# Splitting the last output projection into two token tiles, each summed and stored on its own at the end of the attention phase

A Trainium2 kernel in raw Bass, reviewed for correctness before it was run.

## The reference

~~~python
import numpy as np
import jax
import jax.numpy as jnp
def _softmax(x, axis=-1):
    return jax.nn.softmax(x, axis=axis)
def _gelu(x):
    return jax.nn.gelu(x, approximate=True)
def _silu(x):
    return jax.nn.silu(x)
def _sigmoid(x):
    return jax.nn.sigmoid(x)
def _layernorm(x, axis=-1, eps=1e-05):
    m = jnp.mean(x, axis=axis, keepdims=True)
    v = jnp.var(x, axis=axis, keepdims=True)
    return (x - m) / jnp.sqrt(v + eps)
def _scatter_add(tgt, idx, src, axis=0):
    return tgt.at[idx].add(src)
def _segment_sum(src, seg, n):
    return jax.ops.segment_sum(src, seg, n)
kernel_name = 'mk_prb_d1_jaxref_r8_d067e6'
def setup_inputs(seed: int=0):
    np.random.seed(seed)
    _w = jnp.asarray
    def _L0_attn_setup():
        import jax, jax.numpy as jnp
        import numpy as np
        N_HEADS = 16
        D_HEAD = 128
        D_MODEL = 256
        MAXLEN = 256
        key = jax.random.key(seed)
        ks = jax.random.split(key, 9)
        b, t = (2, 256)
        hd = N_HEADS * D_HEAD
        init = 0.02
        return {'x': jax.random.normal(ks[0], (b, t, D_MODEL), dtype=jnp.float32), 'Wq': jax.random.normal(ks[1], (D_MODEL, hd), dtype=jnp.float32) * init, 'bq': jnp.zeros((hd,), dtype=jnp.float32), 'Wk': jax.random.normal(ks[2], (D_MODEL, hd), dtype=jnp.float32) * init, 'bk': jnp.zeros((hd,), dtype=jnp.float32), 'Wv': jax.random.normal(ks[3], (D_MODEL, hd), dtype=jnp.float32) * init, 'bv': jnp.zeros((hd,), dtype=jnp.float32), 'Wo': jax.random.normal(ks[4], (hd, D_MODEL), dtype=jnp.float32) * init, 'bo': jnp.zeros((D_MODEL,), dtype=jnp.float32)}
    _L0_attn_in = _L0_attn_setup()
    def _L0_ffn_setup():
        import jax, jax.numpy as jnp
        import numpy as np
        BLOCK_SIZE = 32
        HIDDEN_SIZE = 256
        MLP_DIM = 2048
        NVFP4_LUT = jnp.array([0.0, 0.5, 1.0, 1.5, 2.0, 3.0, 4.0, 6.0, 0.0, -0.5, -1.0, -1.5, -2.0, -3.0, -4.0, -6.0], dtype=jnp.float32)
        def dequant_nvfp4(W_packed, scales, block=BLOCK_SIZE):
            N = W_packed.shape[0]
            low = W_packed & 15
            high = W_packed >> 4 & 15
            idx = jnp.stack([low, high], axis=-1).reshape(N, -1)
            vals = NVFP4_LUT[idx]
            K = vals.shape[1]
            vals = vals.reshape(N, K // block, block) * scales[:, :, None]
            return vals.reshape(N, K)
        key = jax.random.key(seed)
        ks = jax.random.split(key, 7)
        x = jax.random.normal(ks[0], (4, 32, HIDDEN_SIZE), dtype=jnp.float32)
        gate_W_packed = jax.random.randint(ks[1], (MLP_DIM, HIDDEN_SIZE // 2), 0, 32, dtype=jnp.int32)
        gate_scales = jax.random.uniform(ks[2], (MLP_DIM, HIDDEN_SIZE // BLOCK_SIZE), dtype=jnp.float32) * 0.1 + 0.001
        up_W_packed = jax.random.randint(ks[3], (MLP_DIM, HIDDEN_SIZE // 2), 0, 32, dtype=jnp.int32)
        up_scales = jax.random.uniform(ks[4], (MLP_DIM, HIDDEN_SIZE // BLOCK_SIZE), dtype=jnp.float32) * 0.1 + 0.001
        down_W_packed = jax.random.randint(ks[5], (HIDDEN_SIZE, MLP_DIM // 2), 0, 32, dtype=jnp.int32)
        down_scales = jax.random.uniform(ks[6], (HIDDEN_SIZE, MLP_DIM // BLOCK_SIZE), dtype=jnp.float32) * 0.1 + 0.001
        return {'x': x, 'gate_W_packed': gate_W_packed, 'gate_scales': gate_scales, 'up_W_packed': up_W_packed, 'up_scales': up_scales, 'down_W_packed': down_W_packed, 'down_scales': down_scales}
    _L0_ffn_in = _L0_ffn_setup()
    _d = {'L0_attn_x': _L0_attn_in['x'], 'L0_attn_Wq': _L0_attn_in['Wq'], 'L0_attn_bq': _L0_attn_in['bq'], 'L0_attn_Wk': _L0_attn_in['Wk'], 'L0_attn_bk': _L0_attn_in['bk'], 'L0_attn_Wv': _L0_attn_in['Wv'], 'L0_attn_bv': _L0_attn_in['bv'], 'L0_attn_Wo': _L0_attn_in['Wo'], 'L0_attn_bo': _L0_attn_in['bo'], 'L0_ffn_gate_W_packed': _L0_ffn_in['gate_W_packed'], 'L0_ffn_gate_scales': _L0_ffn_in['gate_scales'], 'L0_ffn_up_W_packed': _L0_ffn_in['up_W_packed'], 'L0_ffn_up_scales': _L0_ffn_in['up_scales'], 'L0_ffn_down_W_packed': _L0_ffn_in['down_W_packed'], 'L0_ffn_down_scales': _L0_ffn_in['down_scales']}
    _x0 = _d['L0_attn_x']
    _d['L0_attn_x'] = jax.random.normal(jax.random.fold_in(jax.random.key(seed), 1), (2, 1024, 256), dtype=_x0.dtype)
    del _x0
    return _d
def reference(L0_attn_x, L0_attn_Wq, L0_attn_bq, L0_attn_Wk, L0_attn_bk, L0_attn_Wv, L0_attn_bv, L0_attn_Wo, L0_attn_bo, L0_ffn_gate_W_packed, L0_ffn_gate_scales, L0_ffn_up_W_packed, L0_ffn_up_scales, L0_ffn_down_W_packed, L0_ffn_down_scales):
    def _L0_attn_ref(x, Wq, bq, Wk, bk, Wv, bv, Wo, bo):
        import jax, jax.numpy as jnp
        import numpy as np
        N_HEADS = 16
        D_HEAD = 128
        D_MODEL = 256
        MAXLEN = 256
        b, t, _ = x.shape
        h, dh = (N_HEADS, D_HEAD)
        scale = 1.0 / np.sqrt(dh).astype(np.float32)
        q = (x @ Wq + bq).reshape(b, h, t, dh)
        k = (x @ Wk + bk).reshape(b, t, h, dh).transpose(0, 2, 3, 1)
        v = (x @ Wv + bv).reshape(b, t, h, dh).transpose(0, 2, 1, 3)
        logits = jnp.einsum('bhtd,bhds->bhts', q, k) * scale
        mask = jnp.triu(jnp.full((t, t), -jnp.inf, dtype=x.dtype), k=1)
        weights = jax.nn.softmax(logits + mask, axis=-1)
        out = jnp.einsum('bhts,bhsd->bhtd', weights, v)
        out = out.transpose(0, 2, 1, 3).reshape(b, t, h * dh)
        return out @ Wo + bo
    def _L0_ffn_ref(x, gate_W_packed, gate_scales, up_W_packed, up_scales, down_W_packed, down_scales):
        import jax, jax.numpy as jnp
        import numpy as np
        BLOCK_SIZE = 32
        HIDDEN_SIZE = 256
        MLP_DIM = 2048
        NVFP4_LUT = jnp.array([0.0, 0.5, 1.0, 1.5, 2.0, 3.0, 4.0, 6.0, 0.0, -0.5, -1.0, -1.5, -2.0, -3.0, -4.0, -6.0], dtype=jnp.float32)
        def dequant_nvfp4(W_packed, scales, block=BLOCK_SIZE):
            N = W_packed.shape[0]
            low = W_packed & 15
            high = W_packed >> 4 & 15
            idx = jnp.stack([low, high], axis=-1).reshape(N, -1)
            vals = NVFP4_LUT[idx]
            K = vals.shape[1]
            vals = vals.reshape(N, K // block, block) * scales[:, :, None]
            return vals.reshape(N, K)
        B, S, H = x.shape
        xt = x.reshape(B * S, H)
        Wg = dequant_nvfp4(gate_W_packed, gate_scales)
        Wu = dequant_nvfp4(up_W_packed, up_scales)
        Wd = dequant_nvfp4(down_W_packed, down_scales)
        gate = jnp.einsum('th,nh->tn', xt, Wg)
        up = jnp.einsum('th,nh->tn', xt, Wu)
        gelu = jnp.tanh(0.7978845608028654 * (gate + 0.044715 * gate ** 3)) * gate * 0.5 + gate * 0.5
        inter = gelu * up
        out = jnp.einsum('tn,hn->th', inter, Wd)
        return out.reshape(B, S, H)
    x = L0_attn_x
    xn = _layernorm(x, axis=-1)
    x = x + _L0_attn_ref(xn, L0_attn_Wq, L0_attn_bq, L0_attn_Wk, L0_attn_bk, L0_attn_Wv, L0_attn_bv, L0_attn_Wo, L0_attn_bo) + _L0_ffn_ref(xn, L0_ffn_gate_W_packed, L0_ffn_gate_scales, L0_ffn_up_W_packed, L0_ffn_up_scales, L0_ffn_down_W_packed, L0_ffn_down_scales)
    return x
_drawn_inputs = setup_inputs
def setup_inputs(seed=0):
    import zlib
    import numpy as np
    out = dict(_drawn_inputs(seed))
    spreads = {'L0_attn_bq': (0.0, 0.8),
     'L0_attn_bk': (0.0, 0.8),
     'L0_attn_bv': (0.0, 0.8),
     'L0_attn_bo': (0.0, 0.8)}
    factors = {'L0_attn_Wq': 8.0, 'L0_attn_Wk': 8.0, 'L0_attn_Wv': 8.0, 'L0_attn_Wo': 8.0}
    for name, (base, spread) in spreads.items():
        noise = np.random.default_rng([zlib.crc32(name.encode()), seed]).standard_normal(out[name].shape)
        drawn = base * np.exp(spread * noise) if base else spread * noise
        out[name] = jnp.asarray(drawn.astype(out[name].dtype))
    for name, factor in factors.items():
        out[name] = (out[name] * factor).astype(out[name].dtype)
    return out
~~~

## The kernel before

This version passed the check below.

Parts that the change does not touch are left out, as marked.

~~~python
from contextlib import ExitStack
import numpy as np
import concourse.bass as bass
from concourse import mybir
F32, F32R = mybir.dt.float32, mybir.dt.float32r
BF16, I32, F8 = mybir.dt.bfloat16, mybir.dt.int32, mybir.dt.float8e4
ACT = mybir.ActivationFunctionType
ALU = mybir.AluOpType
AX = mybir.AxisListType
P = 128
BATCH, SEQ, DM = 2, 1024, 256
TOK = BATCH * SEQ
HEADS, DH = 16, 128
FF = 2048
QBLOCK = 32
KC = DM // P
NT = TOK // P
N = 512
EPS = 1e-5
SCALE = float(np.float32(1.0) / np.sqrt(np.float32(DH)))
GELU_A, GELU_B = 0.7978845608028654, 0.044715
LOADS = 4
MASKED = -3.0e38
def flat(ap):
    return ap.rearrange("p a b -> p (a b)")
def split_matmul(nc, out, w_hi, w_lo, m_hi, m_lo, start, stop):
    nc.tensor.matmul(out, w_hi, m_hi, start=start, stop=False)
    nc.tensor.matmul(out, w_hi, m_lo, start=False, stop=False)
    return nc.tensor.matmul(out, w_lo, m_hi, start=False, stop=stop)
def wait(eng, sem, count):
    if count > 0:
        eng.wait_ge(sem, count)
def norm_and_ffn(nc, sh, d):
    pass
def attention(nc, sh, d, out):
    NH = BATCH * HEADS
    GROUP = N // (SEQ // HEADS)
    GROUPS = NH // GROUP
    TILES = SEQ // P
    QT = N // P
    LAG = 3
    NJ = FF // P
    TC = TOK // N
    STEPS = NJ * TC
    W6 = 6 * P
    PAIR = 2 * DM
# ... lines 47 to 50 left out
    S = [ps[:, 0:2, :], ps[:, 2:4, :]]
    O, M = ps[:, 4, :], ps[:, 7, :]
    T = [ps[:, 5, :], ps[:, 6, :]]
    D = [ps[:, 4, :], ps[:, 5, :]]
    WT = flat(ps[:, 6:8, :])[:, 0:W6]
    with ExitStack() as c:
        sb = lambda name, shape, dt: c.enter_context(nc.sbuf_tensor(name, shape, dt))
        sem = lambda name: c.enter_context(nc.semaphore(name))
# ... lines 59 to 71 left out
        with ExitStack() as early:
            eb = lambda name, shape, dt: early.enter_context(nc.sbuf_tensor(name, shape, dt))
# ... lines 74 to 95 left out
        ident_zeroed, ident_made, ident_b_made, consts_set, bq_scaled_done = (
            sem(s) for s in ("ident_zeroed", "ident_made", "ident_b_made", "consts_set", "bq_scaled_done"))
        stats_done, mean_done, eps_done, rstd_done, shift_done = (
            sem(s) for s in ("stats_done", "mean_done", "eps_done", "rstd_done", "shift_done"))
        first_rows_done, rows_done = sem("first_rows_done"), sem("rows_done")
        bo_wide_done, bo_t_done, bo_row_done, bo_added = (
            sem(s) for s in ("bo_wide_done", "bo_t_done", "bo_row_done", "bo_added"))
        xt_done, xt_hi_done, xt_lo_done = sem("xt_done"), sem("xt_hi_done"), sem("xt_lo_done")
        ints_done, codes_done, w_rows_done = sem("ints_done"), sem("codes_done"), sem("w_rows_done")
        wt_done, wt_hi_done, wt_lo_done = sem("wt_done"), sem("wt_hi_done"), sem("wt_lo_done")
        gu_done, sq_done, inner_done, th_done, gated_done, hid_done = (
            sem(s) for s in ("gu_done", "sq_done", "inner_done", "th_done", "gated_done", "hid_done"))
        hid_hi_done, hid_lo_done, down_done, acc_done = (
            sem(s) for s in ("hid_hi_done", "hid_lo_done", "down_done", "acc_done"))
        kv_loaded, wq_loaded = sh["kv_loaded"], sh["wq_loaded"]
        kv_hi_done, kv_lo_done = sh["kv_hi_done"], sh["kv_lo_done"]
        wo_loaded, vw_loaded, vw_hi_done, vw_lo_done = (
            sem(s) for s in ("wo_loaded", "vw_loaded", "vw_hi_done", "vw_lo_done"))
        wq_hi_done, wq_lo_done, qp_done, q_even_done, q_odd_done = (
            sem(s) for s in ("wq_hi_done", "wq_lo_done", "qp_done", "q_even_done", "q_odd_done"))
        wo_hi_done, wo_lo_done = sem("wo_hi_done"), sem("wo_lo_done")
        mask_zeroed, mask_made = sem("mask_zeroed"), sem("mask_made")
        q_hi_done, q_lo_done = sem("q_hi_done"), sem("q_lo_done")
        scores_done, max_done, exp_done, inv_done, probs_done = (
            sem(s) for s in ("scores_done", "max_done", "exp_done", "inv_done", "probs_done"))
        pt_done, pt_hi_done, pt_lo_done = sem("pt_done"), sem("pt_hi_done"), sem("pt_lo_done")
        pv_done, o_hi_done, o_lo_done = sem("pv_done"), sem("o_hi_done"), sem("o_lo_done")
        job_done, job_hi_done, job_lo_done = sem("job_done"), sem("job_hi_done"), sem("job_lo_done")
        out_stored = sem("out_stored")
        block = c.enter_context(nc.Block())
        FIRST, EARLY, LATE = range(3)
        EVEN = {0: {EARLY: "K0"}, 1: {FIRST: "K1"}, 2: {EARLY: "O0a"}, 3: {LATE: "O0b"}, 4: {EARLY: "V0", LATE: "V1"},
                6: {FIRST: "O1a"}, 7: {FIRST: "O1b"}}
        ODD = {0: {EARLY: "V2"}, 1: {FIRST: "K1"}, 2: {EARLY: "V3"}, 3: {LATE: "O0a"}, 4: {EARLY: "O0b", LATE: "K0"},
               6: {FIRST: "O1a"}, 7: {FIRST: "O1b"}}
        JOBS = {h: ODD if h % 2 else EVEN for h in range(NH)}
        JOBS[0] = {0: {EARLY: "V0"}, 1: {EARLY: "K1"}, 4: {EARLY: "V1"}, 5: {EARLY: "V2"}, 6: {EARLY: "K0"}, 7: {EARLY: "V3"}}
        JOBS[1] = {i: row for i, row in ODD.items() if i not in (0, 2)}
        JOBS[NH - 2] = {**EVEN, 5: {EARLY: "K1+"}, 6: {EARLY: "O1a"}, 7: {EARLY: "O1b"}}
        JOBS[NH - 1] = {0: {EARLY: "V2"}, 1: {FIRST: "V3"}, 2: {FIRST: "O0a", EARLY: "O0b"}, 4: {FIRST: "O1a"}, 5: {FIRST: "O1b"}}
        END = [("O", NH - 1, 1, 0), ("O", NH - 1, 1, 1), ("O", NH - 1, 0, 1), ("O", NH - 1, 0, 0)]
        PV_AT = {0: ((0, "left"),), 3: ((1, "left"),), 4: ((1, "right"),)}
        PV_AT_LAST = {0: ((0, "left"),), 2: ((1, "left"), (1, "right"))}
        Q_AFTER = {1: (0, 1), 2: (2, 3), 4: (4, 5), 5: (6, 7)}
        W_FIRST = {1: (0, 1), 3: (2, 3)}
        LAST_TILES = (4, 5, 6, 7, 1, 2, 3, 0)
        TAIL = {STEPS - 2: ("K", 0, 0)}
        X_AFTER_Q = {2: 1, 6: 2}
        W_AFTER_Q = {3: 0, 5: 1}
        ROWS_AT = {0: (4, 5), 1: (6, 7), 4: (8, 9), 5: (10, 11), 6: (12, 13), 7: (14, 15)}
        STATS_AT, SHIFT_AT = {2: 2, 4: 3}, {0: 1, 3: 2, 5: 3}
        INTS_AT = {0: (1, 0), 1: (1, 2), 5: (2, 0), 6: (2, 2)}
        CODES_AT, CODE_ROWS_AT, RSTDS_AT = {0: 0, 2: 1, 7: 2}, {1: 0, 4: 1}, {2: 2, 4: 3}
        X_AFTER_F = {0: 3}
        BO_WIDE_AT, BO_ROW_AT = 9, 12
        ADD_BIAS_AT = {10 * g + 13 + part: (g, part) for g in range(TC) for part in range(4)}
# ... lines 152 to 160 left out
        ORDER = [TAIL[k] for k in sorted(TAIL)]
# ... lines 162 to 197 left out
        TURNS = [("Q", 0, u) for u in range(8)] + [("F", k, 0) for k in range(STEPS)]
# ... lines 199 to 207 left out
        halves_at = lambda k: (((k - 3) // 2, 0) if k % 2 else ((k - 4) // 2, 1)) if k >= 3 else None
        v_view = lambda tile, j: tile[:, :, 2 * j:2 * j + 2, :]
        def pt_blocks(tile, i, ch):
            first, stride, blocks = pt_first(i, ch), pt_stride(i, ch), min(QT, i + 1 - ch * QT)
            return tile[:, first:first + stride * (blocks - 1) + 1:stride, :]
        def pt_keys(tile, m, b):
            i = max(QT * m, b)
            first = pt_first(i, b // QT) + pt_stride(i, b // QT) * (b % QT)
            return flat(tile[:, first:first + QT * (m + 1) - i, :])
        bank_a = bank_of("S", NH - 1, tile_of(NH - 1, TILES - 1))
        bank_b = bank_of("S", NH - 1, tile_of(NH - 1, TILES - 2))
        O_LAST = [bank_a[:, 1, :], bank_b[:, 1, :]]
        elsewhere = {("K", 0, 1): T[1], ("V", 0, 1): O, ("K", 1, 0): O, END[1]: bank_b[:, 0, :], END[3]: bank_a[:, 0, :]}
        o_bank = lambda h, half, part: O_LAST[part] if half == 0 and h + 1 == NH else O
        bank_for = lambda job: elsewhere.get(job, M)
        as_v = lambda bank: bank.rearrange("p (t a k) -> p a t k", t=2, a=2)
        def freed_by(job):
            if job in (END[1], END[3], ("K", 0, 1), ("V", 0, 1)):
                return 0
            return max((nth[other] for other in ORDER[:nth[job] - 1] if (other in elsewhere) == (job in elsewhere)), default=0)
        xt_bank = lambda b: 4 + b % KC
        x_tiles = d["x"].rearrange("(t p) k -> p t k", p=P)
        kv_cols = lambda name, first, width: d[name].rearrange("(c p) n -> p c n", p=P)[:, :, first:first + width]
        @block.sync
        def _(sp):
            def load_x(tiles, arrived):
                sp.dma_start(rows_acc[:, tiles, :], x_tiles[:, tiles, :]).then_inc(arrived, 16)
            def load_raw(j):
                wait(sp, ints_done, j - 1)
                slot = j % 2
                dst = raw[:, slot, :]
                rows, cols = slice(j * P, (j + 1) * P), slice(j * P // 2, (j + 1) * P // 2)
                sp.dma_start(dst[:, 0:P], d["gate"][rows, :]).then_inc(raw_in[slot], 16)
                sp.dma_start(dst[:, P:2 * P], d["up"][rows, :]).then_inc(raw_in[slot], 16)
                sp.dma_start(dst[:, 2 * P:3 * P].rearrange("p (c k) -> p c k", c=2),
                             d["down"].rearrange("(c p) k -> p c k", p=P)[:, :, cols]).then_inc(raw_in[slot], 16)
            def load_scales(first, last, arrived, parts):
                for part in parts:
                    if part < 2:
                        dst, src = scales[:, first:last, 8 * part:8 * part + 8], d[("gate_scales", "up_scales")[part]]
                        src = src.rearrange("(j p) b -> p j b", p=P)[:, first:last, :]
                    else:
                        h = part - 2
                        dst = scales[:, first:last, 16 + 4 * h:20 + 4 * h]
                        src = d["down_scales"][h * P:(h + 1) * P, :].rearrange("p (j b) -> p j b", b=4)[:, first:last, :]
                    sp.dma_start(dst, src).then_inc(arrived, 16)
            def load_q_block(n):
                wait(sp, wq_lo_done, n - LOADS + 1)
                sp.dma_start(wq_in[:, n % LOADS, :, :], kv_cols("wq", n % HEADS * DH, DH)
                             ).then_inc(wq_loaded[n % LOADS], 16)
            def load_vw(pair):
                sp.wait_ge(kv_lo_done, pair + 1)
                for h in (2 * pair, 2 * pair + 1):
                    sp.dma_start(kv_in[:, :, h % 2 * DH:(h % 2 + 1) * DH], kv_cols("wv", h % HEADS * DH, DH)
                                 ).then_inc(vw_loaded, 16)
            def load_wo(h):
                wait(sp, wo_lo_done, h)
                rows = slice(h % HEADS * DH, (h % HEADS + 1) * DH)
                sp.dma_start(wo_in[:], d["wo"][rows, :]).then_inc(wo_loaded, 16)
            def load_kw(pair):
                wait(sp, vw_lo_done, pair)
                sp.dma_start(kv_in[:], kv_cols("wk", pair * 2 * DH % (HEADS * DH), 2 * DH)).then_inc(kv_loaded, 16)
            def store(b):
                for half, ab in ((0, 0), (0, 1), (1, 0), (1, 1)) if b == 0 else [job[2:] for job in END]:
                    g = b * (SEQ // P // 2) + 2 * half + ab
                    sp.wait_ge(job_lo_done, nth[("O", b * HEADS + HEADS - 1, half, ab)])
                    sp.dma_start(out.rearrange("(t p) k -> p t k", p=P)[:, 2 * g:2 * g + 2, :],
                                 rows_acc[:, 2 * g:2 * g + 2, :]).then_inc(out_stored, 16)
            load_x(slice(0, 2), x_in[0])
            load_q_block(0)
            load_x(slice(4, 8), x_in[2])
            load_q_block(2)
            load_q_block(3)
            load_raw(0)
            load_q_block(4)
            load_q_block(5)
            load_scales(0, 2, first_scales_in, range(4))
            load_x(slice(12, 16), x_in[4])
            load_raw(1)
            for n in range(6, HEADS):
                load_q_block(n)
                if n in (6, 8, 10, 12):
# ... lines 290 to 292 left out
            load_raw(3)
            sp.dma_start(bo_col[:], d["bo"]).then_inc(bo_in, 16)
            for name in ("bk", "bv"):
                sp.dma_start(sh[name][:], d[name]).then_inc(kv_bias_in, 16)
            for n in range(HEADS, HEADS + LOADS):
                load_q_block(n)
            for j in range(4, NJ):
                load_raw(j)
            load_kw(0)
            load_wo(0)
            load_vw(0)
            for h in range(NH):
                if h == HEADS + 2:
                    store(0)
                if new_group(h):
                    o = h // GROUP + 1
                    for n in range(o * HEADS + LOADS, min((o + 1) * HEADS + LOADS, GROUPS * HEADS)):
                        load_q_block(n)
                if h + 1 < NH:
                    load_wo(h + 1)
                if h % 2 and h + 1 < NH:
                    load_vw((h + 1) // 2)
                if h % 2 == 0 and h // 2 + 1 < NH // 2:
                    load_kw(h // 2 + 1)
            store(1)
            sp.wait_ge(out_stored, 16 * (NT // 2))
        @block.scalar
        def _(act):
            def wq_high(n):
                act.wait_ge(wq_loaded[n % LOADS], 16 * (n // LOADS + 1))
                wait(act, qp_done, n - LOADS + 1)
                nc.scalar.activation(flat(wq_hi[:, n % LOADS, :, :]), flat(wq_in[:, n % LOADS, :, :]), ACT.Copy
                                     ).then_inc(wq_hi_done, 1)
            def q_evacuate(o, u):
                n = 2 * u + 1
                if u == 0:
                    wait(act, q_lo_done, 2 * GROUP * o)
                act.wait_ge(qp_done, o * HEADS + n + 1)
                dst = q_all[:].rearrange("p m r c -> p (m r) c")[:, :, n:n + 1]
                nc.scalar.activation(dst.rearrange("p a b -> p (a b)"), bank_of("Q", o, u)[:, 1, :], ACT.Identity,
                                     bias=bq_scaled[:, n:n + 1], scale=SCALE).then_inc(q_odd_done, 1)
            def q_ahead(u):
                for n in (2 * u + 4, 2 * u + 5):
                    if n < HEADS:
                        wq_high(n)
            def row(t):
                g = t // 4
                act.wait_ge(shift_done, g + 1)
                wait(act, xt_done, KC * (g - 1))
                nc.scalar.activation(xn_rows[:, g % 2, t % 4, :], rows_acc[:, t, :], ACT.Identity, bias=shift[:, t:t + 1],
                                     scale=rstd[:, t:t + 1]).then_inc(rows_done, 1)
            def xn_high(g):
# ... lines 345 to 359 left out
            def vw_high(pair):
                act.wait_ge(vw_loaded, 32 * (pair + 1))
                if pair:
                    act.wait_ge(job_done, nth[("V", pair - 1, 3)])
                nc.scalar.activation(flat(vw_hi[:]), flat(kv_in[:]), ACT.Copy).then_inc(vw_hi_done, 1)
            def kw_high(pair):
                if pair:
                    act.wait_ge(job_done, nth[("K", 2 * pair - 1, 1)])
                act.wait_ge(kv_loaded, 16 * (pair + 1))
                nc.scalar.activation(flat(kv_hi[:]), flat(kv_in[:]), ACT.Copy).then_inc(kv_hi_done, 1)
            def evacuate(job):
                if job is None or job[0] == "O":
                    return
                act.wait_ge(job_done, nth[job])
                if job[0] == "K":
                    _, h, half = job
# ... lines 376 to 400 left out
            def exps(s):
                act.wait_ge(max_done, s + 1)
                row = probs(s, tile_at(s))
                nc.scalar.activation(row, row, ACT.Exp,
                                     bias=neg_max[:, s % 16:s % 16 + 1], scale=-1.0,
                                     accum_out=row_sum[:, s % 16:s % 16 + 1]).then_inc(exp_done, 1)
            act.dma_start(rows_acc[:, 2:4, :], x_tiles[:, 2:4, :]).then_inc(x_in[1], 16)
            act.dma_start(wq_in[:, 1, :, :], kv_cols("wq", DH, DH)).then_inc(wq_loaded[1], 16)
            act.dma_start(bq[:], d["bq"]).then_inc(bq_in, 16)
            act.dma_start(rows_acc[:, 8:12, :], x_tiles[:, 8:12, :]).then_inc(x_in[3], 16)
            wq_high(0)
            wq_high(1)
# ... lines 413 to 437 left out
            for k in range(STEPS):
# ... lines 439 to 451 left out
                if k == BO_ROW_AT:
                    act.wait_ge(bo_t_done, 1)
                    nc.scalar.activation(bo_row[:], M[:, 0:DM], ACT.Copy).then_inc(bo_row_done, 1)
                if k == STEPS - 8:
                    kw_high(0)
# ... lines 457 to 488 left out
                    q_split(h + 1, 0)
                if i == 6 and new_group(h):
                    q_split(h + 1, 0)
                if i == 3 and h + 2 == NH:
                    q_split(h + 1, 1)
                for m in o_after(h, i):
                    o_high(h - 1, m)
                for u in q_steps(h, i):
                    q_evacuate(h // GROUP + 1, u)
                    for n in (2 * u + 4, 2 * u + 5):
                        if n < HEADS:
                            wq_high((h + 1) // GROUP * HEADS + n)
            exps(NH * TILES - 1)
            pt_high(NH * TILES - 3)
            pt_high(NH * TILES - 2)
            pt_high(NH * TILES - 1)
            o_high(NH - 1, 1)
            o_high(NH - 1, 0)
        @block.gpsimd
        def _(pool):
            def low(dst, src, high, high_done, count, done):
                pool.wait_ge(high_done, count)
                nc.gpsimd.tensor_tensor(dst, src, high.bitcast(F32), ALU.subtract).then_inc(done, 1)
            def vw_low(pair):
                low(flat(vw_lo[:]), flat(kv_in[:]), flat(vw_hi[:]), vw_hi_done, pair + 1, vw_lo_done)
            def kw_low(pair):
                low(flat(kv_lo[:]), flat(kv_in[:]), flat(kv_hi[:]), kv_hi_done, pair + 1, kv_lo_done)
            def wq_low(n):
                slot = n % LOADS
                low(flat(wq_lo[:, slot, :, :]), flat(wq_in[:, slot, :, :]), flat(wq_hi[:, slot, :, :]), wq_hi_done, n + 1,
                    wq_lo_done)
            def q_low(h, half):
                rows = q_all[:, h % GROUP, half * 32:half * 32 + 32, :].rearrange("p r c -> p (r c)")
                low(q_of(h, half)[1], rows, q_of(h, half)[0], q_hi_done, q_count(h, half), q_lo_done)
            def rstds(g):
                pool.wait_ge(eps_done, g + 1)
                tiles = slice(4 * g, 4 * g + 4)
                nc.gpsimd.tensor_tensor(rstd[:, tiles], var_eps[:, tiles], minus_half[:, tiles], ALU.pow
                                        ).then_inc(rstd_done, 1)
            def make_codes(j):
                pool.wait_ge(ints_done, j + 1)
                wait(pool, w_rows_done, j)
                nc.gpsimd.tensor_tensor(codes[:], mag[:], sgn[:], ALU.add).then_inc(codes_done, 1)
            def make_rows(j):
                pool.wait_ge(codes_done, j + 1)
# ... lines 534 to 542 left out
            def add_bias(g, part):
                pool.wait_ge(bo_row_done, 1)
                pool.wait_ge(acc_done, half_no(g * (TC + 1) + TC, 1))
                row = rows_acc[:, 4 * g + part, :]
                nc.gpsimd.tensor_tensor(row, row, bo_row[:], ALU.add).then_inc(bo_added, 1)
            nc.gpsimd.memset(sh["ident_b"][:], 0.0).then_inc(sh["masks_zeroed"], 1)
            pool.wait_ge(sh["masks_zeroed"], 1)
# ... lines 550 to 624 left out
        def _(dve):
            def statistics(first, last):
                for t in range(first, last):
                    if t in (0, 2) or t >= 4 and t % 4 == 0:
                        dve.wait_ge(x_in[t // 2 if t < 4 else t // 4 + 1], 16)
                    nc.vector.bn_stats(stats[:, t, :], rows_acc[:, t, :]).then_inc(stats_done, 1)
            def variances(g):
                for t in range(4 * g, 4 * g + 4):
                    dve.wait_ge(stats_done, t + 1)
                    nc.vector.bn_aggr(mean_var[:, t, :], stats[:, t, :]).then_inc(mean_done, 1)
                dve.wait_ge(mean_done, 4 * g + 4)
                nc.vector.tensor_scalar(var_eps[:, 4 * g:4 * g + 4], mean_var[:, 4 * g:4 * g + 4, 1], EPS, None,
                                        ALU.add).then_inc(eps_done, 1)
            def shifts(g):
                dve.wait_ge(rstd_done, g + 1)
                tiles = slice(4 * g, 4 * g + 4)
                nc.vector.scalar_tensor_tensor(shift[:, tiles], mean_var[:, tiles, 0], -1.0, rstd[:, tiles], ALU.mult, ALU.mult
# ... lines 642 to 647 left out
            def xn_low(g):
                for b in (2 * g, 2 * g + 1):
                    ch = b % KC
                    dve.wait_ge(xt_hi_done, b + 1)
                    nc.vector.tensor_tensor(xn_lo[:, ch, g * N:(g + 1) * N], ps[:, xt_bank(b), :],
                                            xn_hi[:, ch, g * N:(g + 1) * N].bitcast(F32), ALU.subtract
                                            ).then_inc(xt_lo_done, 1)
            def integer(j, part):
                slot = j % 2
                if part == 0:
                    dve.wait_ge(raw_in[slot], j // 2 * 48 + 48)
                    wait(dve, codes_done, j)
                dst = mag if part < 2 else sgn
                pairs = dst[:].rearrange("p (k two) -> p k two", two=2)
# ... lines 662 to 670 left out
            def weights_low(j):
                dve.wait_ge(wt_hi_done, j + 1)
                nc.vector.tensor_tensor(w_lo[:, slot_of(j), :], WT, w_hi[:, slot_of(j), :].bitcast(F32), ALU.subtract
                                        ).then_inc(wt_lo_done, 1)
            def add_down(p, b):
                tc = p % TC
                if p == tc * (TC + 1) + 2 * TC:
                    dve.wait_ge(bo_added, 4 * tc + 4)
                dve.wait_ge(down_done, half_no(p, b))
                sums = flat_acc[:, (2 * tc + b) * PAIR:(2 * tc + b + 1) * PAIR]
                nc.vector.tensor_tensor(sums, D[b], sums, ALU.add).then_inc(acc_done, 1)
            def evacuate(job):
                if job is None:
                    return
                if job[0] == "K":
                    _, h, half = job
                    dve.wait_ge(job_hi_done, nth_hi[job])
                    k_hi, k_lo = k_of(h, half)
                    ins = nc.vector.scalar_tensor_tensor(k_lo, bank_for(job), bk[:, h % HEADS:h % HEADS + 1],
                                                         k_hi.bitcast(F32), ALU.add, ALU.subtract)
                elif job[0] == "V":
                    dve.wait_ge(job_hi_done, nth_hi[job])
                    ins = nc.vector.tensor_tensor(v_view(v_lo, job[2]), as_v(bank_for(job)),
                                                  v_view(v_hi, job[2]).bitcast(F32), ALU.subtract)
                else:
                    _, h, half, ab = job
                    dve.wait_ge(job_done, nth[job])
                    g = h // HEADS * (SEQ // P // 2) + 2 * half + ab
                    sums = flat_acc[:, g * PAIR:(g + 1) * PAIR]
                    ins = nc.vector.tensor_tensor(sums, bank_for(job), sums, ALU.add)
                ins.then_inc(job_lo_done, 1)
            def wq_low(n):
                dve.wait_ge(wq_hi_done, n + 1)
                slot = n % LOADS
                nc.vector.tensor_tensor(
                    flat(wq_lo[:, slot, :, :]), flat(wq_in[:, slot, :, :]), flat(wq_hi[:, slot, :, :]).bitcast(F32),
                    ALU.subtract).then_inc(wq_lo_done, 1)
            def q_evacuate(o, u):
                n = 2 * u
                dve.wait_ge(qp_done, o * HEADS + n + 1)
                dst = q_all[:].rearrange("p m r c -> p (m r) c")[:, :, n:n + 1]
                nc.vector.tensor_scalar(dst.rearrange("p a b -> p (a b)"), bank_of("Q", o, u)[:, 0, :], bq[:, n:n + 1],
                                        SCALE, ALU.add, ALU.mult).then_inc(q_even_done, 1)
            def q_step(o, u):
                if u == 0:
                    dve.wait_ge(q_lo_done, 2 * GROUP * o)
                    dve.wait_ge(wq_lo_done, o * HEADS + LOADS)
                q_evacuate(o, u)
                for n in (2 * u + 4, 2 * u + 5):
                    if n < HEADS:
                        wq_low(o * HEADS + n)
            def pt_low(s, ch):
                i = tile_at(s)
                at = chunk_no(s, ch)
                blocks = min(QT, i + 1 - ch * QT)
                dve.wait_ge(pt_hi_done, at + 1)
                nc.vector.tensor_tensor(
                    pt_blocks(pt_lo, i, ch), T[at % 2][:, 0:blocks * P].rearrange("p (a b) -> p a b", b=P),
                    pt_blocks(pt_hi, i, ch).bitcast(F32), ALU.subtract).then_inc(pt_lo_done, 1)
            def o_low(h, half):
                for part, cols in enumerate(o_parts(h, half)):
                    dve.wait_ge(o_hi_done, o_count(h, half, part))
                    hi, lo = (t[:, cols] for t in o_of(h, half))
                    nc.vector.scalar_tensor_tensor(lo, o_bank(h, half, part)[:, cols], bv[:, h % HEADS:h % HEADS + 1],
                                                   hi.bitcast(F32), ALU.add, ALU.subtract).then_inc(o_lo_done, 1)
            statistics(0, 4)
            variances(0)
# ... lines 738 to 742 left out
            for part in range(4):
                integer(0, part)
            dve.wait_ge(bq_in, 16)
            for u in range(8):
                q_evacuate(0, u)
# ... lines 748 to 761 left out
            for k in range(STEPS):
                at, (gate, up) = act_buf[:, k % 4, :], (bank_of("F", k, 0)[:, n, :] for n in range(2))
                if k == STEPS - 1:
                    add_down(*halves_at(k - 1))
                dve.wait_ge(sq_done, k + 1)
                nc.vector.scalar_tensor_tensor(at, at, 1.0, gate, ALU.add, ALU.mult).then_inc(inner_done, 1)
                if k and k < STEPS - 1 and halves_at(k - 1):
                    add_down(*halves_at(k - 1))
                dve.wait_ge(th_done, k + 1)
                nc.vector.scalar_tensor_tensor(at, at, 1.0, gate, ALU.add, ALU.mult).then_inc(gated_done, 1)
                dve.wait_ge(gated_done, k + 1)
                nc.vector.scalar_tensor_tensor(at, at, 0.5, up, ALU.mult, ALU.mult).then_inc(hid_done, 1)
                if k - 1 in X_AFTER_F:
                    xn_low(X_AFTER_F[k - 1])
                if 3 + k // 4 < NJ:
                    integer(3 + k // 4, k % 4)
                if k == BO_WIDE_AT:
                    dve.wait_ge(bo_in, 16)
                    for h in range(KC):
                        nc.vector.tensor_scalar(bo_wide[:, h, :], ident[:], 0.0, bo_col[:, h:h + 1], ALU.mult, ALU.add
# ... lines 782 to 784 left out
                if k == STEPS - 3:
                    dve.wait_ge(kv_bias_in, 32)
                evacuate(TAIL.get(k))
            add_down(*halves_at(STEPS - 1))
            add_down(*halves_at(STEPS))
            dve.wait_ge(mask_made, 1)
            for s in range(NH * TILES):
                h, i = divmod(s, TILES)
# ... lines 793 to 797 left out
                evacuate(job_of(h, i, FIRST))
                dve.wait_ge(scores_done, s + 1)
                tile, width = tile_of(h, i), (tile_of(h, i) + 1) * P
                nc.vector.tensor_tensor_reduce(
                    probs(s, tile), flat(bank_of("S", h, tile))[:, 0:width], mask_row[:, SEQ - width:SEQ],
                    -1.0, -MASKED, ALU.add, ALU.min, neg_max[:, s % 16:s % 16 + 1]).then_inc(max_done, 1)
                evacuate(job_of(h, i, EARLY))
                if s == 1:
                    add_down(*halves_at(STEPS + 1))
                    add_down(*halves_at(STEPS + 2))
                for m in o_after(h, i):
                    o_low(h - 1, m)
                for u in q_steps(h, i):
                    q_step(h // GROUP + 1, u)
            def pt_lows(s):
                for ch in range(banks_of(tile_at(s))):
                    pt_low(s, ch)
            end = NH * TILES
            pt_lows(end - 3)
            pt_lows(end - 2)
            pt_lows(end - 1)
            o_low(NH - 1, 1)
            o_low(NH - 1, 0)
            for job in END:
                evacuate(job)
        @block.tensor
        def _(pe):
            def bank_free(*turn):
                if place[turn] < 2:
                    return
                kind, a, b = TURNS[place[turn] - 2]
                if kind == "S":
                    pe.wait_ge(max_done, step_of(a, b) + 1)
                elif kind == "F":
                    pe.wait_ge(hid_done, a + 1)
                else:
                    pe.wait_ge(q_even_done, a * GROUP + b + 1)
                    pe.wait_ge(q_odd_done, a * GROUP + b + 1)
            def idle(products):
                for _ in range(products):
                    nc.tensor.matmul(M[:, 0:P], sh["ident_b"][:], sh["ident_b"][:], start=True, stop=True)
            def transpose_xn(g):
                wait(pe, xt_lo_done, KC * g)
                for t in range(4):
# ... lines 842 to 872 left out
            def down(p, b):
# ... lines 874 to 878 left out
                for t in range(2):
                    cols = slice((2 * b + t) * P, (2 * b + t + 1) * P)
                    for k in (2 * p, 2 * p + 1):
                        slot = slot_of(chunk_j(k))
                        last = split_matmul(nc, D[b][:, t * DM:(t + 1) * DM], hid_hi[:, k % 4, cols], hid_lo[:, k % 4, cols],
                                            w_hi[:, slot, 4 * P:W6], w_lo[:, slot, 4 * P:W6], k == 2 * p, k == 2 * p + 1)
                last.then_inc(down_done, 1)
            def project_k(h, half):
                pe.wait_ge(kv_lo_done, h // 2 + 1)
                first = h // HEADS * SEQ + half * N
                part, cols = slice(h % 2 * DH, (h % 2 + 1) * DH), slice(first, first + N)
                for ch in range(KC):
                    last = split_matmul(nc, bank_for(("K", h, half)), kv_hi[:, ch, part], kv_lo[:, ch, part], xn_hi[:, ch, cols],
                                        xn_lo[:, ch, cols], ch == 0, ch == KC - 1)
                return last
            def project_v(pair, j):
                pe.wait_ge(vw_lo_done, pair + 1)
                for t in range(2):
                    first = pair * 2 // HEADS * SEQ + (2 * j + t) * P
                    part = slice(first, first + P)
                    for ch in range(KC):
                        last = split_matmul(nc, bank_for(("V", pair, j))[:, t * 2 * DH:(t + 1) * 2 * DH], xn_hi[:, ch, part],
                                            xn_lo[:, ch, part], vw_hi[:, ch, :], vw_lo[:, ch, :], ch == 0, ch == KC - 1)
                return last
            def output(h, half, ab):
                pe.wait_ge(wo_lo_done, h + 1)
                pe.wait_ge(o_lo_done, o_count(h, half, 1 - ab))
                hi, lo = o_of(h, half)
                for t in range(2):
                    cols = slice((2 * ab + t) * P, (2 * ab + t + 1) * P)
                    last = split_matmul(nc, bank_for(("O", h, half, ab))[:, t * DM:(t + 1) * DM], hi[:, cols], lo[:, cols],
                                        wo_hi[:, h % 2, :], wo_lo[:, h % 2, :], True, True)
                return last
            def run(job):
                if job is None:
                    return
                wait(pe, job_lo_done, freed_by(job))
                last = {"K": project_k, "V": project_v, "O": output}[job[0]](*job[1:])
                last.then_inc(job_done, 1)
            def q_step(o, u):
                bank_free("Q", o, u)
                cols = slice(o * N, (o + 1) * N)
                for v in range(2):
                    n = o * HEADS + 2 * u + v
                    pe.wait_ge(wq_lo_done, n + 1)
                    for ch in range(KC):
                        last = split_matmul(nc, bank_of("Q", o, u)[:, v, :], wq_hi[:, n % LOADS, ch, :],
                                            wq_lo[:, n % LOADS, ch, :], xn_hi[:, ch, cols], xn_lo[:, ch, cols],
                                            ch == 0, ch == KC - 1)
                    last.then_inc(qp_done, 1)
            def first_q_step():
                for v in range(2):
                    pe.wait_ge(wq_lo_done, v + 1)
                    for ch in range(KC):
                        pe.wait_ge(xt_hi_done, ch + 1)
                        for w in (wq_hi, wq_lo):
                            nc.tensor.matmul(bank_of("Q", 0, 0)[:, v, :], w[:, v, ch, :], xn_hi[:, ch, 0:N],
# ... lines 936 to 1054 left out
def layer(nc, d, out):
    with ExitStack() as c:
        sb = lambda name, shape, dt: c.enter_context(nc.sbuf_tensor(name, shape, dt))
        sh = {
            "xn_hi": sb("xn_hi", [P, KC, TOK], F32R), "xn_lo": sb("xn_lo", [P, KC, TOK], F32R),
            "acc": sb("acc", [P, KC, TOK], F32), "ident": sb("ident", [P, P], F32),
            "ps": c.enter_context(nc.psum_tensor("ps", [P, 8, N], F32)),
        }
        sem = lambda name: c.enter_context(nc.semaphore(name))
# ... lines 1064 to 1073 left out
def kernel(**inputs):
# ... lines 1075 to 1086 left out
    for short, (name, shape) in names.items():
# ... lines 1088 to 1093 left out
        d[short] = nc.dram_tensor(f"in_{short}", a.shape, mybir.dt.from_np(a.dtype), kind="ExternalInput").ap()
    out = nc.dram_tensor("out", (TOK, DM), F32, kind="ExternalOutput").ap()
# ... lines 1096 to 1099 left out
~~~

## The change

The change shortens the tail of the kernel. The last output job, `END[3]`, covers two token tiles. Each tile now signals its own product, gets its own VectorE add into `rows_acc`, and is stored by its own DMA, one from the sync queue and one from the scalar queue. The first tile's sum and store can then proceed while the second tile is still being multiplied, and the final add and store are half as long.

~~~diff
--- before.py
+++ after.py
@@ -120,9 +120,9 @@
             sem(s) for s in ("scores_done", "max_done", "exp_done", "inv_done", "probs_done"))
         pt_done, pt_hi_done, pt_lo_done = sem("pt_done"), sem("pt_hi_done"), sem("pt_lo_done")
         pv_done, o_hi_done, o_lo_done = sem("pv_done"), sem("o_hi_done"), sem("o_lo_done")
         job_done, job_hi_done, job_lo_done = sem("job_done"), sem("job_hi_done"), sem("job_lo_done")
-        out_stored = sem("out_stored")
+        last_product_done, last_sum_done, out_stored = (sem(s) for s in ("last_product_done", "last_sum_done", "out_stored"))
         block = c.enter_context(nc.Block())
         FIRST, EARLY, LATE = range(3)
         EVEN = {0: {EARLY: "K0"}, 1: {FIRST: "K1"}, 2: {EARLY: "O0a"}, 3: {LATE: "O0b"}, 4: {EARLY: "V0", LATE: "V1"},
                 6: {FIRST: "O1a"}, 7: {FIRST: "O1b"}}
@@ -227,8 +227,12 @@
             return max((nth[other] for other in ORDER[:nth[job] - 1] if (other in elsewhere) == (job in elsewhere)), default=0)
         xt_bank = lambda b: 4 + b % KC
         x_tiles = d["x"].rearrange("(t p) k -> p t k", p=P)
         kv_cols = lambda name, first, width: d[name].rearrange("(c p) n -> p c n", p=P)[:, :, first:first + width]
+        def store_last(eng, t):
+            tile = SEQ // P + t
+            eng.wait_ge(last_sum_done, t + 1)
+            eng.dma_start(out.rearrange("(t p) k -> p t k", p=P)[:, tile, :], rows_acc[:, tile, :]).then_inc(out_stored, 16)
         @block.sync
         def _(sp):
             def load_x(tiles, arrived):
                 sp.dma_start(rows_acc[:, tiles, :], x_tiles[:, tiles, :]).then_inc(arrived, 16)
@@ -267,9 +271,9 @@
             def load_kw(pair):
                 wait(sp, vw_lo_done, pair)
                 sp.dma_start(kv_in[:], kv_cols("wk", pair * 2 * DH % (HEADS * DH), 2 * DH)).then_inc(kv_loaded, 16)
             def store(b):
-                for half, ab in ((0, 0), (0, 1), (1, 0), (1, 1)) if b == 0 else [job[2:] for job in END]:
+                for half, ab in ((0, 0), (0, 1), (1, 0), (1, 1)) if b == 0 else [job[2:] for job in END[:3]]:
                     g = b * (SEQ // P // 2) + 2 * half + ab
                     sp.wait_ge(job_lo_done, nth[("O", b * HEADS + HEADS - 1, half, ab)])
                     sp.dma_start(out.rearrange("(t p) k -> p t k", p=P)[:, 2 * g:2 * g + 2, :],
                                  rows_acc[:, 2 * g:2 * g + 2, :]).then_inc(out_stored, 16)
@@ -314,9 +318,10 @@
                     load_vw((h + 1) // 2)
                 if h % 2 == 0 and h // 2 + 1 < NH // 2:
                     load_kw(h // 2 + 1)
             store(1)
-            sp.wait_ge(out_stored, 16 * (NT // 2))
+            store_last(sp, 0)
+            sp.wait_ge(out_stored, 16 * (NT // 2 + 1))
         @block.scalar
         def _(act):
             def wq_high(n):
                 act.wait_ge(wq_loaded[n % LOADS], 16 * (n // LOADS + 1))
@@ -503,8 +508,9 @@
             pt_high(NH * TILES - 2)
             pt_high(NH * TILES - 1)
             o_high(NH - 1, 1)
             o_high(NH - 1, 0)
+            store_last(act, 1)
         @block.gpsimd
         def _(pool):
             def low(dst, src, high, high_done, count, done):
                 pool.wait_ge(high_done, count)
@@ -817,10 +823,14 @@
             pt_lows(end - 2)
             pt_lows(end - 1)
             o_low(NH - 1, 1)
             o_low(NH - 1, 0)
-            for job in END:
+            for job in END[:3]:
                 evacuate(job)
+            for t in range(2):
+                dve.wait_ge(last_product_done, t + 1)
+                row = rows_acc[:, SEQ // P + t, :]
+                nc.vector.tensor_tensor(row, bank_for(END[3])[:, t * DM:(t + 1) * DM], row, ALU.add).then_inc(last_sum_done, 1)
         @block.tensor
         def _(pe):
             def bank_free(*turn):
                 if place[turn] < 2:
@@ -907,15 +917,18 @@
                 for t in range(2):
                     cols = slice((2 * ab + t) * P, (2 * ab + t + 1) * P)
                     last = split_matmul(nc, bank_for(("O", h, half, ab))[:, t * DM:(t + 1) * DM], hi[:, cols], lo[:, cols],
                                         wo_hi[:, h % 2, :], wo_lo[:, h % 2, :], True, True)
+                    if (h, half, ab) == END[3][1:]:
+                        last.then_inc(last_product_done, 1)
                 return last
             def run(job):
                 if job is None:
                     return
                 wait(pe, job_lo_done, freed_by(job))
                 last = {"K": project_k, "V": project_v, "O": output}[job[0]](*job[1:])
-                last.then_inc(job_done, 1)
+                if job != END[3]:
+                    last.then_inc(job_done, 1)
             def q_step(o, u):
                 bank_free("Q", o, u)
                 cols = slice(o * N, (o + 1) * N)
                 for v in range(2):
~~~

## The check

The check is the build for the chip, then a run in the instruction-level simulator with its race detector on. The run must end, and the outputs must be finite and agree with the reference within bounds. The ways it can end:

A. it passes
B. a data race: two accesses to the same memory (SBUF, PSUM or DRAM) that nothing orders, a PSUM bank conflict among them
C. a semaphore race: a wait that different increments can meet, or an increment or clear that is not ordered with a wait and can change what the wait sees
D. deadlock or hang: instructions wait on each other for ever, whether the build finds the cycle, the simulator stops, or the run times out
E. NaN or inf turns up in an output or on the way
F. wrong values: finite, but they differ from the reference by more than the check allows
G. a read of memory that was never written or still holds another tile's data, or an access out of bounds
H. the build refuses the kernel: no space, an operand or instruction that the hardware rules do not allow, or a check of the builder such as low-precision accumulation
I. the chip stops the program with an error

## The review, before the run

**PSUM bank of the last job (least trusted).** `elsewhere` gives `END[3]` the view `bank_a[:, 0, :]`. That is 512 fp32 per partition, or 2 KiB, so exactly one bank. In `output`, tile t writes columns `t * DM:(t + 1) * DM`: 0–255 for t=0 and 256–511 for t=1, both in that bank and on all 128 partitions.

The new `last.then_inc(last_product_done, 1)` sits inside the t loop. After the third matmul of t=0 the semaphore is 1, and PE goes straight on to three more matmuls into columns 256–511. The only waits in `output` are at its top.

On VectorE, `dve.wait_ge(last_product_done, t + 1)` with t=0 passes at 1. The add then reads `bank_for(END[3])[:, 0:256]`. Nothing orders that read against PE's t=1 writes: PE does not wait for `last_sum_done`, and VectorE does not wait for count 2 before its first add.

The columns are disjoint, but the bank and quadrants are the same. The Trainium skill's PSUM page says a TensorE write beside a VectorE read in one bank and quadrant collides even at disjoint columns, and that guarding must be by bank rather than by address.

Before the change, `evacuate(END[3])` waited for `job_done`, which was raised after both tiles, so the bank was quiet. The visible code elsewhere keeps to one engine per bank. `Q` signals per bank, `D` and `T` are whole banks, and `O_LAST` puts the two early-released parts in `bank_a[:, 1, :]` and `bank_b[:, 1, :]`.

Could timing hide it? VectorE first finishes a 512-column add for `END[2]`, during which PE may get through much of `END[3]`. That is chance and not an order, so a detector that works from semaphores would still report it.

**Accumulation bits.** The t=1 start flag clears written-bits for the whole bank, but the t=0 group has already had its three products. The data stays, and the old version did the same. Safe.

**`job_done` / `job_lo_done`.** `run` skips the increment for `END[3]`, and VectorE evacuates only `END[:3]`. Assuming `END[3]` is last in `ORDER` (the lines that build it are partly hidden), no later `nth` shifts. `store(1)` waits only on the first three END jobs. `freed_by(END[3])` is 0, as before. Safe.

**One increment per instruction.** `run` does not add a second `then_inc` to the matmul that already carries `last_product_done`. The test `(h, half, ab) == END[3][1:]` matches only `(NH-1, 0, 0)`. Safe.

**`last_product_done`.** PE increments it twice, and VectorE waits for 1 and then 2. **`last_sum_done`.** VectorE increments it twice; SP waits for 1 and ACT for 2. Each wait has one set of increments that can meet it. Safe.

**`out_stored`.** `store(0)` makes 4 DMAs, `store(1)` makes 3, and `store_last` makes one each on SP and ACT. That is 9 × 16 = 144. The wait is `16 * (NT // 2 + 1)` = 16 × 9 = 144, which needs every DMA in full. Safe.

**Addresses.** The old `END[3]` had g = 4, so `flat_acc` columns 2048–2559, which are tiles 8 and 9. The new `SEQ // P + t` is 8 and 9. The PSUM half t matches tile 8+t, since `cols` for ab=0 is `t * P`. Values are right.

**`rows_acc` ordering.** The SP DMA reads tile 8 while VectorE updates tile 9; the bytes are disjoint and each store waits for its own sum. Earlier adds into these rows are ordered through PE, whose `END[2]` waits `job_lo_done` for `END[0]` before `END[3]` runs. Safe.

**Deadlock.** ACT reaches `store_last(act, 1)` after `o_high(NH - 1, 0)`, and nothing later on ACT is awaited. The chain PE → VectorE → DMA is acyclic.

**Build rules.** The add has one PSUM input and an SBUF output. The DMA is plain and HWDGE-issued, with two-dimensional patterns. Three extra-purpose semaphores are now used where there was one.

Chances: A 0.13, B 0.79, C 0.02, D 0.01, E 0.005, F 0.015, G 0.01, H 0.015, I 0.005.

Forecast: B

## The result

The version failed with a data race.

~~~text
PsumBankConflict: PSUM bank conflict (core 0): DVE READ(ps) and the earlier PE WRITE(ps) both use PSUM bank 2, partitions 0-31, and nothing orders them: the earlier instruction is PE instruction #7556 and engine DVE is only synchronized with PE instructions through #7553. Two engines may not access one 2048-byte PSUM bank within the same 32-partition quadrant at the same time, reads included and whether or not their bytes overlap (here partitions 0-127 on PE and 0-127 on DVE): the bank is one single-ported RAM per partition and the hardware does not arbitrate. On trn2 the NEFF runs to completion and NRT reports TRAINIUM_NC_ERROR_TYPE_PSUM_COLLISION (NRT_EXEC_COMPLETED_WITH_ERR, code 1004), a colliding read can return corrupted data and a colliding Activation or DVE write is mostly dropped; measured for every pairing of a PE write, an Activation read or write and a DVE read or write in one block, clean across quadrants and across banks. Order the two with a semaphore wait, or put them on different banks. (neuron-cc's scheduler fences such pairs, in a pass concourse does not run; Tile serializes the accesses to each PSUM bank.)
Prior Instruction I-17627 :  PE Matmult out=[dt.float32@ps_set+1280:[[4096, 128], [1, 256]]] in=[dt.float32r@wo_hi_set+256:[[512, 128], [1, 256]], dt.float32r@k_lo_right_set+128:[[512, 128], [1, 128]]] start_tensor_calc=False stop_tensor_calc=True tile_size=(128, 128) tile_position=(0, 0)  update:S[last_product_done]++1
Current Instruction I-7739 : DVE TensorTensor wait:S[last_product_done]>=1 out=[dt.float32@acc_set+2048:[[4096, 128], [1, 256]]] in=[dt.float32@ps_set+1024:[[4096, 128], [1, 256]], dt.float32@acc_set+2048:[[4096, 128], [1, 256]]] op=AluOpType.add  update:S[last_sum_done]++1
~~~

## The repair

A later version passed the same check. Against the failing version:

~~~diff
--- before.py
+++ after.py
@@ -212,18 +212,19 @@
             return tile[:, first:first + stride * (blocks - 1) + 1:stride, :]
         def pt_keys(tile, m, b):
             i = max(QT * m, b)
             first = pt_first(i, b // QT) + pt_stride(i, b // QT) * (b % QT)
             return flat(tile[:, first:first + QT * (m + 1) - i, :])
         bank_a = bank_of("S", NH - 1, tile_of(NH - 1, TILES - 1))
         bank_b = bank_of("S", NH - 1, tile_of(NH - 1, TILES - 2))
         O_LAST = [bank_a[:, 1, :], bank_b[:, 1, :]]
         elsewhere = {("K", 0, 1): T[1], ("V", 0, 1): O, ("K", 1, 0): O, END[1]: bank_b[:, 0, :], END[3]: bank_a[:, 0, :]}
+        LAST_BANKS = [bank_a[:, 0, :], T[0]]
         o_bank = lambda h, half, part: O_LAST[part] if half == 0 and h + 1 == NH else O
         bank_for = lambda job: elsewhere.get(job, M)
         as_v = lambda bank: bank.rearrange("p (t a k) -> p a t k", t=2, a=2)
         def freed_by(job):
             if job in (END[1], END[3], ("K", 0, 1), ("V", 0, 1)):
                 return 0
             return max((nth[other] for other in ORDER[:nth[job] - 1] if (other in elsewhere) == (job in elsewhere)), default=0)
         xt_bank = lambda b: 4 + b % KC
         x_tiles = d["x"].rearrange("(t p) k -> p t k", p=P)
@@ -823,19 +824,19 @@
             pt_lows(end - 2)
             pt_lows(end - 1)
             o_low(NH - 1, 1)
             o_low(NH - 1, 0)
             for job in END[:3]:
                 evacuate(job)
             for t in range(2):
                 dve.wait_ge(last_product_done, t + 1)
                 row = rows_acc[:, SEQ // P + t, :]
-                nc.vector.tensor_tensor(row, bank_for(END[3])[:, t * DM:(t + 1) * DM], row, ALU.add).then_inc(last_sum_done, 1)
+                nc.vector.tensor_tensor(row, LAST_BANKS[t][:, 0:DM], row, ALU.add).then_inc(last_sum_done, 1)
         @block.tensor
         def _(pe):
             def bank_free(*turn):
                 if place[turn] < 2:
                     return
                 kind, a, b = TURNS[place[turn] - 2]
                 if kind == "S":
                     pe.wait_ge(max_done, step_of(a, b) + 1)
                 elif kind == "F":
@@ -910,19 +911,22 @@
                         last = split_matmul(nc, bank_for(("V", pair, j))[:, t * 2 * DH:(t + 1) * 2 * DH], xn_hi[:, ch, part],
                                             xn_lo[:, ch, part], vw_hi[:, ch, :], vw_lo[:, ch, :], ch == 0, ch == KC - 1)
                 return last
             def output(h, half, ab):
                 pe.wait_ge(wo_lo_done, h + 1)
                 pe.wait_ge(o_lo_done, o_count(h, half, 1 - ab))
                 hi, lo = o_of(h, half)
                 for t in range(2):
                     cols = slice((2 * ab + t) * P, (2 * ab + t + 1) * P)
-                    last = split_matmul(nc, bank_for(("O", h, half, ab))[:, t * DM:(t + 1) * DM], hi[:, cols], lo[:, cols],
+                    to = bank_for(("O", h, half, ab))[:, t * DM:(t + 1) * DM]
+                    if (h, half, ab) == END[3][1:]:
+                        to = LAST_BANKS[t][:, 0:DM]
+                    last = split_matmul(nc, to, hi[:, cols], lo[:, cols],
                                         wo_hi[:, h % 2, :], wo_lo[:, h % 2, :], True, True)
                     if (h, half, ab) == END[3][1:]:
                         last.then_inc(last_product_done, 1)
                 return last
             def run(job):
                 if job is None:
                     return
                 wait(pe, job_lo_done, freed_by(job))
                 last = {"K": project_k, "V": project_v, "O": output}[job[0]](*job[1:])
~~~

## Which parts matter

Each of these was run through the same check:

- only the part of the repair at lines 221 to 221 (from `o_bank = lambda h, half, part: O_LAST[part] if half == 0 and h + 1 == `) of the failing version: failed with a data race, as before
- the repair without its part at lines 832 to 832 (from `nc.vector.tensor_tensor(row, bank_for(END[3])[:, t * DM:(t + 1) * DM],`) of the failing version: gave wrong values ("output 0 (2, 1024, 256): relative error 9.326e-02 (under 2e-2 is asked for); farthest at (1, 205, 6): -27.272565841674805 for 9.608134269714355")
- the repair without its part at lines 919 to 919 (from `last = split_matmul(nc, bank_for(("O", h, half, ab))[:, t * DM:(t + 1)`) of the failing version: failed with a data race, as before

## Why

**The fault.** The change lets VectorE read half of a PSUM bank while PE may still be writing the other half. `elsewhere` puts `END[3]` in one view, `bank_a[:, 0, :]`. In `output`, tile t goes to columns `t * DM:(t + 1) * DM` of that view, so both tiles share one 2 KiB bank on all 128 partitions. The added `last.then_inc(last_product_done, 1)` is inside the loop over t, so the count reaches 1 after the third matmul of t=0. PE then issues three more matmuls into columns 256–511 with no further wait. On VectorE, `dve.wait_ge(last_product_done, t + 1)` at t=0 needs only 1, and the add then reads columns 0–255.

**The numbers in the message.**
- The VectorE operand is `ps_set+1024`. With 512 fp32 per bank, that is bank 2, column 0. Its output `acc_set+2048` is tile 8, which is t=0, and its wait is `last_product_done>=1`.
- The PE output is `ps_set+1280`, which is bank 2, column 256, so t=1. The flags `start_tensor_calc=False stop_tensor_calc=True` mark the third product of `split_matmul`, the one that raises the count to 2.
- VectorE is synchronized through PE #7553 and the conflict is with #7556. The gap of three matches the three products of t=1.

The message calls the PE write the earlier access. In the simulated order, therefore, t=1 had been issued before the read, but no semaphore guaranteed that it was over. Disjoint columns do not help, because the rule is per bank and 32-partition quadrant.

Before the change, VectorE's `evacuate` waited on `job_done`, which was raised after both tiles, so the bank was quiet.

**The repair.** `LAST_BANKS = [bank_a[:, 0, :], T[0]]` gives each tile its own bank. `T[0]` is `ps[:, 5, :]`, so t=1 moves to bank 5. The override `to = LAST_BANKS[t][:, 0:DM]`, passed to `split_matmul`, moves the write. `LAST_BANKS[t][:, 0:DM]` in VectorE's add moves the read. The t=0 read of bank 2 can then run beside writes to bank 5, and each bank is read only after its own increment. This is a cure, since the two engines no longer share a bank during the overlap.

**The partial runs.**
- The definition alone still races, because nothing uses it.
- Without the change to the `split_matmul` call, the race returns. PE still writes both tiles into bank 2, so nothing orders the t=0 read against the t=1 writes.
- Without the change to the VectorE add, the race is not reported but values are wrong. For t=1 VectorE still reads columns 256–511 of bank 2, where this job no longer puts a product. The farthest element, (1, 205, 6), is token 205 of batch 1. That lies in tokens 128–255, which is tile 9, or t=1.

So moving the write removes the conflict, and moving the read keeps the result right.

**Not involved.** `store_last`, the shortened `END[:3]` loops, the skipped `job_done` increment and the new `out_stored` total all stay unchanged in the version that passed.

**Not settled.** The failing run's output values are not shown. Waiting for `last_product_done` to reach 2 before the first add would also order the pair, but it would give up the overlap between the first sum and the second product (not run). Why bank 5 is free at that point depends partly on hidden lines. The repaired version passing the race detector is the evidence for it.

## On a chip

Yes, if the two accesses overlap in time: the Trainium skill's PSUM page reports that a TensorE write beside a VectorE read in one bank and quadrant raises `PSUM_COLLISION` (status 1004) even at disjoint columns, and that the colliding read mostly returns wrong data. Whether the t=0 read really meets the t=1 matmuls depends on timing, including the `END[2]` add that VectorE finishes first, and no chip run is shown.

## The review in hindsight

The review forecast B and named the exact pair. The deciding step was to place the increment inside the t loop and then ask what holds PE back: "PE does not wait for `last_sum_done`, and VectorE does not wait for count 2 before its first add." It then judged by bank and quadrant and did not accept disjoint columns as safe. It also compared with the old `job_done` wait, which covered both tiles.

Its remark on timing held up too. The message describes the PE write as the earlier access and still reports it, as the review expected of a detector that works from semaphores.



## What to carry to other kernels

When one completion signal is split into several so that a consumer can start early, list what the producer still writes after the first signal and in which PSUM bank and quadrant. Disjoint columns of one bank do not make a TensorE write and a VectorE read independent; use separate banks, after checking that every earlier user of the newly chosen bank is ordered before the write, or wait for the last write. When a product moves to another bank, move its reader in the same edit: here, moving only the write cleared the race report and gave wrong values.
